# Preamble reordered: wv load and transposes moved first, bias products regrouped on TensorE, their semaphores and the PSUM bank of M block 3 reassigned

A Trainium2 kernel in raw Bass, reviewed for correctness before it was run.

## The reference

~~~python
import numpy as np
import jax
import jax.numpy as jnp
def _softmax(x, axis=-1):
    return jax.nn.softmax(x, axis=axis)
def _gelu(x):
    return jax.nn.gelu(x, approximate=True)
def _silu(x):
    return jax.nn.silu(x)
def _sigmoid(x):
    return jax.nn.sigmoid(x)
def _layernorm(x, axis=-1, eps=1e-05):
    m = jnp.mean(x, axis=axis, keepdims=True)
    v = jnp.var(x, axis=axis, keepdims=True)
    return (x - m) / jnp.sqrt(v + eps)
def _scatter_add(tgt, idx, src, axis=0):
    return tgt.at[idx].add(src)
def _segment_sum(src, seg, n):
    return jax.ops.segment_sum(src, seg, n)
kernel_name = 'mk_adj_preln_d1_adj_r2_d87f23'
def setup_inputs(seed: int=0):
    np.random.seed(seed)
    _w = jnp.asarray
    def _rec_inputs():
        import jax
        import jax.numpy as jnp
        _gk = jax.random.key(seed)
        x = -0.0002928 + 1 * jax.random.normal(jax.random.fold_in(_gk, 1), (4096, 512), jnp.float32)
        _a = jax.random.bernoulli(jax.random.fold_in(_gk, 2), 0.000976562, (4096, 4096))
        _a = jnp.logical_or(_a, jnp.swapaxes(_a, -1, -2))
        _a = jnp.logical_or(_a, jnp.eye(4096, dtype=bool))
        _af = _a.astype(jnp.float32)
        adj = _af
        return (x, adj)
    x, adj = _rec_inputs()
    def _L0_gnn_setup():
        import jax, jax.numpy as jnp
        import numpy as np
        import math
        SENT_DIM = 512
        N_SENT = 2048
        key = jax.random.key(seed)
        ks = jax.random.split(key, 8)
        D = SENT_DIM
        s = 1.0 / math.sqrt(D)
        return {'sent_embed': jax.random.normal(ks[0], (N_SENT, D), dtype=jnp.float32), 'adj_tensor': jax.random.randint(ks[1], (N_SENT, N_SENT), 0, 2).astype(jnp.float32), 'W_q': jax.random.uniform(ks[2], (D, D), jnp.float32, -s, s), 'b_q': jax.random.uniform(ks[3], (D,), jnp.float32, -s, s), 'W_k': jax.random.uniform(ks[4], (D, D), jnp.float32, -s, s), 'b_k': jax.random.uniform(ks[5], (D,), jnp.float32, -s, s), 'W_v': jax.random.uniform(ks[6], (D, D), jnp.float32, -s, s), 'b_v': jax.random.uniform(ks[7], (D,), jnp.float32, -s, s)}
    _L0_gnn_all = _L0_gnn_setup()
    _L0_gnn_in = {k: v for k, v in _L0_gnn_all.items() if k in ('W_q', 'b_q', 'W_k', 'b_k', 'W_v', 'b_v')}
    del _L0_gnn_all
    return {'x': x, 'adj': adj, 'L0_gnn_W_q': _L0_gnn_in['W_q'], 'L0_gnn_b_q': _L0_gnn_in['b_q'], 'L0_gnn_W_k': _L0_gnn_in['W_k'], 'L0_gnn_b_k': _L0_gnn_in['b_k'], 'L0_gnn_W_v': _L0_gnn_in['W_v'], 'L0_gnn_b_v': _L0_gnn_in['b_v']}
def reference(x, adj, L0_gnn_W_q, L0_gnn_b_q, L0_gnn_W_k, L0_gnn_b_k, L0_gnn_W_v, L0_gnn_b_v):
    import jax
    import jax.numpy as jnp
    def _L0_gnn_ref(sent_embed, adj_tensor, W_q, b_q, W_k, b_k, W_v, b_v):
        import jax, jax.numpy as jnp
        import numpy as np
        import math
        SENT_DIM = 512
        N_SENT = 2048
        q = sent_embed @ W_q.T + b_q
        k = sent_embed @ W_k.T + b_k
        v = sent_embed @ W_v.T + b_v
        scale = 1.0 / math.sqrt(sent_embed.shape[-1])
        z = scale * (q @ k.T)
        spare_z = z * adj_tensor
        spare_z = jnp.where(spare_z == 0.0, jnp.asarray(-10000.0, spare_z.dtype), spare_z)
        attn = jax.nn.softmax(spare_z, axis=1)
        out = attn @ v
        return jax.nn.relu(out)
    h = jnp.maximum(_layernorm(x, axis=-1), 0.0)
    x = x + _L0_gnn_ref(h, adj, L0_gnn_W_q, L0_gnn_b_q, L0_gnn_W_k, L0_gnn_b_k, L0_gnn_W_v, L0_gnn_b_v)
    return x
_drawn_inputs = setup_inputs
def setup_inputs(seed=0):
    import zlib
    import numpy as np
    out = dict(_drawn_inputs(seed))
    spreads = {}
    factors = {'L0_gnn_W_q': 5.579,
     'L0_gnn_b_q': 8.0,
     'L0_gnn_W_k': 5.623,
     'L0_gnn_b_k': 8.0,
     'L0_gnn_b_v': 3.31}
    for name, (base, spread) in spreads.items():
        noise = np.random.default_rng([zlib.crc32(name.encode()), seed]).standard_normal(out[name].shape)
        drawn = base * np.exp(spread * noise) if base else spread * noise
        out[name] = jnp.asarray(drawn.astype(out[name].dtype))
    for name, factor in factors.items():
        out[name] = (out[name] * factor).astype(out[name].dtype)
    return out
~~~

## The kernel before

This version passed the check below.

Parts that the change does not touch are left out, as marked.

~~~python
from contextlib import ExitStack
import concourse.bass as bass
from concourse import mybir
F32 = mybir.dt.float32
F16 = mybir.dt.float16
I32 = mybir.dt.int32
U32 = mybir.dt.uint32
ALU = mybir.AluOpType
ACT = mybir.ActivationFunctionType
AX_X = mybir.AxisListType.X
ABSMAX = bass.bass_isa.ReduceOp.absmax
P = 128
NODES = 4096
DIM = 512
KC = DIM // P
TILES = NODES // P
PAIR = 2
CHUNK = 512
CHUNKS = NODES // CHUNK
BLOCKS = CHUNK // P
BATCH = 2
BATCHES = CHUNKS // BATCH
SQ = 32
QUADS = P // SQ
QUARTERS = 4
GROUP = 4
GROUPS = TILES // GROUP
EPS = 1e-5
SCALE = 1.0 / DIM ** 0.5
MASKED = -10000.0
LOWEST = -3.0e38
TINY = 1e-30
EXPONENT = 0x7F800000
WARM_UPS = 9
HEADROOM = 16.0
P_SCALE = 16384.0
def adj_preln_attention(nc, x, adj, wq, bq, wk, bk, wv, bv, out):
    ctx = ExitStack()
    with ctx:
        def sb(name, shape, dt):
            return ctx.enter_context(nc.sbuf_tensor(name, shape, dt))
        def pb(name, shape, dt=F32):
            return ctx.enter_context(nc.psum_tensor(name, shape, dt))
        def sem(name):
            return ctx.enter_context(nc.semaphore(name))
# ... lines 46 to 58 left out
        tT_f32 = sb("tT_f32", [P, KC, P], F32)
        u_cols = sb("u_cols", [P, KC], F32)
        x_again = sb("x_again", [P, DIM], F32)
        o_rows = sb("o_rows", [P, DIM], F32)
# ... lines 63 to 74 left out
        mag = [mag_v, mag_m]
        mag_all = [sb("mag_all_v", [P, KC], F32), sb("mag_all_m", [P, KC + 1], F32)]
        top = [sb(f"top{k}", [P, 1], F32) for k in range(2)]
        up = [sb(f"up{k}", [P, 1], F32) for k in range(2)]
        up_inv = [sb(f"up_inv{k}", [P, 1], F32) for k in range(2)]
        gain = sb("gain", [P, 1], F32)
        neg_gain = sb("neg_gain", [P, 1], F32)
        gain_inv = sb("gain_inv", [P, 1], F32)
        masked_at = sb("masked_at", [P, 1], F32)
        out_gain = sb("out_gain", [P, 1], F32)
        bq_bk = sb("bq_bk", [P, 1], F32)
        b_cols = sb("b_cols", [P, 2, KC], F32)
        zeros = sb("zeros", [P, P], F32)
        stats = sb("stats", [P, GROUP, 6], F32)
        mean_var = sb("mean_var", [P, GROUP, 2], F32)
        mean = sb("mean", [P, TILES], F32)
        var_eps = sb("var_eps", [P, TILES], F32)
        root = sb("root", [P, TILES], F32)
        rstd = sb("rstd", [P, TILES], F32)
        newton = sb("newton", [P, GROUP], F32)
        half = KC * DIM
        wv_sb = ring[0][:, 0:half].rearrange("p (k n) -> p k n", k=KC)
        wk_sb = ring[0][:, half:2 * half].rearrange("p (k n) -> p k n", k=KC)
        wq_sb = ring[1][:, 0:half].rearrange("p (k n) -> p k n", k=KC)
        wvT = ring[1][:, half:2 * half].bitcast(F16).rearrange("p (s k n) -> p s k n", s=2, k=KC)
        wvT_hi, wvT_lo = wvT[:, 0], wvT[:, 1]
        w_all = penalty[0]
        dot_waste = penalty[1]
        def as_rows(pair):
            return pair.rearrange("p c s -> p (c s)").bitcast(F32)
        v_f32 = [as_rows(b[:, :, :]) for b in p_pair]
        normal = [as_rows(p_turned[0][:, u * CHUNK:(u + 1) * CHUNK, :]) for u in range(2)]
        m_f32 = [as_rows(pT_pair[d // 2][:, :, :, :].rearrange("p m c s -> p (m c) s")
                         [:, d % 2 * CHUNK:(d % 2 + 1) * CHUNK, :]) for d in range(KC)]
        bk_wide = normal[0].rearrange("p (k n) -> p k n", k=KC)
        z_bank = [pb(f"z{u}", [P, CHUNK]) for u in range(2)]
        p_bank = [pb(f"p{u}", [P, CHUNK]) for u in range(2)]
        o_bank = [pb(f"o{u}", [P, DIM]) for u in range(2)]
        tT_banks = pb("tT", [P, KC, PAIR * P])
        tT_bank = [tT_banks[:, b * KC // 2:(b + 1) * KC // 2, :].rearrange("p k n -> p (k n)") for b in range(2)]
        hT_bank = [b[:, :].rearrange("p (k n) -> p k n", k=KC) for b in p_bank]
        wvT_bank = hT_bank + [b.rearrange("p (k n) -> p k n", k=KC) for b in tT_bank]
        u_bank, w_bank, bq_bk_bank = o_bank[0][:, 0:KC], o_bank[1][:, :], z_bank[0][:, 0:1]
        m_bank = [z_bank[1][:, :], tT_bank[0], tT_bank[1], o_bank[0][:, :]]
        v_bank = z_bank
        wv_loaded = sem("wv_loaded")
        wq_loaded = sem("wq_loaded")
        wk_loaded = sem("wk_loaded")
        bias_loaded = sem("bias_loaded")
        bv_loaded = sem("bv_loaded")
        x_loaded = sem("x_loaded")
        x_back = sem("x_back")
        stored = sem("stored")
        ident_zero = sem("ident_zero")
        ident_ready = sem("ident_ready")
        zeros_ready = sem("zeros_ready")
        wvT_ready = sem("wvT_ready")
        wide_ready = sem("wide_ready")
        m_ready = sem("m_ready")
        bias_products_ready = sem("bias_products_ready")
        m_copied = sem("m_copied")
        u_copied = sem("u_copied")
        w_copied = sem("w_copied")
        bqbk_copied = sem("bqbk_copied")
        mag_ready = sem("mag_ready")
        mag_reduced = sem("mag_reduced")
        scale_seq = sem("scale_seq")
        scales_ready = sem("scales_ready")
        wvT_scaled_hi = sem("wvT_scaled_hi")
        wvT_scaled_lo = sem("wvT_scaled_lo")
        m_scaled_hi = sem("m_scaled_hi")
        m_scaled_lo = sem("m_scaled_lo")
        u_scaled = sem("u_scaled")
        stats_ready = sem("stats_ready")
        aggregated = sem("aggregated")
        var_ready = sem("var_ready")
        root_ready = sem("root_ready")
        inv_root = sem("inv_root")
        newton_seq = sem("newton_seq")
        rstd_ready = sem("rstd_ready")
        normed = sem("normed")
        hT_ready = sem("hT_ready")
        hT_hi_ready = sem("hT_hi_ready")
        hT_lo_ready = sem("hT_lo_ready")
        dots_done = sem("dots_done")
        v_ready = sem("v_ready")
        v_copied = sem("v_copied")
        v_lo_ready = sem("v_lo_ready")
        s_all_ready = sem("s_all_ready")
        tT_ready = sem("tT_ready")
        tT_copied = sem("tT_copied")
        tT_hi_ready = sem("tT_hi_ready")
        tT_lo_ready = sem("tT_lo_ready")
        s_tile_ready = sem("s_tile_ready")
        z_ready = sem("z_ready")
        scored = sem("scored")
        penalised = sem("penalised")
        masked = sem("masked")
        max_ready = sem("max_ready")
        p_ready = sem("p_ready")
        p_hi_ready = sem("p_hi_ready")
        p_lo_ready = sem("p_lo_ready")
        turned = sem("turned")
        moved_by_vector = sem("moved_by_vector")
        moved_by_scalar = sem("moved_by_scalar")
        pv_done = sem("pv_done")
        sum_ready = sem("sum_ready")
        inv_ready = sem("inv_ready")
        row_out_ready = sem("row_out_ready")
        o_scaled = sem("o_scaled")
        finished = sem("finished")
        adj_loaded = [[sem(f"adj_loaded{u}{q}") for q in range(QUARTERS)] for u in range(2)]
        class At:
            def __init__(self, half, u):
                self.half, self.u, self.n = half, u, half * 2 + u
            def back(self, k=1):
                d = self.u - k
                return At(self.half + d // 2, d % 2)
        def known(v):
            return isinstance(v, int)
        def tile_in(g, j):
            return At(g * (GROUP // 2) + j // 2, j % 2)
        def due(count):
            return not known(count) or count > 0
        def wide(ap3, n):
            if known(n):
                return ap3[:, :, n * P:(n + 1) * P]
            return ap3[:, :, bass.ds(n * P, P)]
        def cols(ap3, k, n):
            if known(n):
                return ap3[:, k, n * P:(n + 1) * P]
            return ap3[:, k, bass.ds(n * P, P)]
        def tile_of(ap3, n, a, b):
            if known(n):
                return ap3[:, n, a:b]
            return ap3[:, bass.ds(n, 1), a:b].rearrange("p o d -> p (o d)")
        def quadrant_moves(copy, u, targets):
            for p in targets:
                for q in range(QUADS):
                    src = p_turned[u][q * SQ:(q + 1) * SQ, :, :].rearrange(
                        "c (m b a) s -> c m b (a s)", m=BATCH * BLOCKS, b=QUADS)[:, :, p, :]
                    dst = pT_pair[u][p * SQ:(p + 1) * SQ, :, q * SQ:(q + 1) * SQ, :].rearrange(
                        "c m a s -> c m (a s)")
                    ins = copy(dst, src)
            return ins
        block = ctx.enter_context(nc.Block())
        @block.sync
        def _(sp):
            for j, b in enumerate((bq, bk)):
                sp.dma_start(b_cols[:, j, :], b.rearrange("(k p) -> p k", p=P),
                             allow_slow_non_contiguous=True).then_inc(bias_loaded, 16)
            sp.dma_start(wq_sb, wq.rearrange("(k p) n -> p k n", p=P)).then_inc(wq_loaded, 16)
            sp.dma_start(wv_sb, wv.rearrange("(k p) n -> p k n", p=P)).then_inc(wv_loaded, 16)
            sp.dma_start(wk_sb, wk.rearrange("(k p) n -> p k n", p=P)).then_inc(wk_loaded, 16)
            x_groups = x.rearrange("(g t p) d -> g p t d", t=GROUP, p=P)
            sp.dma_start(rows[:, 0:GROUP, :], x_groups[0]).then_inc(x_loaded, 16)
            with sp.Fori(1, GROUPS) as g:
                first = sp.snap(g * GROUP)
                sp.wait_ge(x_loaded, 16 * g)
                sp.dma_start(rows[:, bass.ds(first, GROUP), :],
                             x_groups[bass.ds(g, 1)].rearrange("o p t d -> (o p) t d")
                             ).then_inc(x_loaded, 16)
            sp.dma_start(bv_all[:, :], bv.rearrange("(o n) -> o n", o=1).partition_broadcast(P)
                         .rearrange("p o n -> p (o n)")).then_inc(bv_loaded, 16)
            def start(n):
                return n * P if known(n) else sp.snap(n * P)
            def load_adj(at, row, q):
                w = NODES // QUARTERS
                sp.dma_start(ring[at.u][:, q * w:(q + 1) * w],
                             adj[bass.ds(row, P), q * w:(q + 1) * w]).then_inc(adj_loaded[at.u][q], 16)
            sp.wait_ge(m_ready, KC)
            for q in range(QUARTERS):
                load_adj(At(0, 0), 0, q)
            def step(at, has_next=True, stores=True, prev=True, reload=True):
                row, row_back, row_next = start(at.n - 2), start(at.n - 1), start(at.n + 1)
                for q in range(QUARTERS):
                    if has_next:
                        if prev:
                            sp.wait_ge(p_ready, CHUNKS * at.back().n + 2 * q + 2)
                        load_adj(at.back(-1), row_next, q)
                    if q == 1 and stores:
                        done = at.back(2)
                        sp.wait_ge(finished, done.n + 1)
                        sp.dma_start(out[bass.ds(row, P), :], o_rows[:, :]).then_inc(stored, 16)
                    if q == 2 and reload:
                        m = at.back()
                        if due(m.n):
                            sp.wait_ge(finished, m.n)
                        sp.dma_start(x_again[:, :], x[bass.ds(row_back, P), :]).then_inc(x_back, 16)
            sp.wait_ge(v_ready, TILES)
            step(At(0, 0), prev=False, stores=False, reload=False)
            step(At(0, 1), stores=False)
            step(At(1, 0))
            step(At(1, 1))
            with sp.Fori(2, TILES // 2 - 1) as i:
                step(At(i, 0))
                step(At(i, 1))
            last = TILES // 2 - 1
            step(At(last, 0))
            step(At(last, 1), has_next=False)
            step(At(last + 1, 0), has_next=False)
            step(At(last + 1, 1), has_next=False, reload=False)
            sp.wait_ge(stored, 16 * TILES)
        @block.gpsimd
        def _(pool):
            nc.gpsimd.memset(ident[:, :], 0.0).then_inc(ident_zero, 1)
            nc.gpsimd.memset(zeros[:, :], 0.0).then_inc(zeros_ready, 1)
            pool.wait_ge(ident_zero, 1)
            nc.gpsimd.affine_select(out=ident[:, :], in_=ident[:, :], compare_op=ALU.not_equal, fill=1.0,
                                    base=0, pattern=[[-1, P]], channel_multiplier=1
                                    ).then_inc(ident_ready, 1)
            pool.wait_ge(mag_ready, 1)
            nc.gpsimd.partition_all_reduce(mag_all[0][:, :], mag[0][:, :], P, ABSMAX).then_inc(mag_reduced, 1)
            def low_v(at):
                pool.wait_ge(v_copied, at.n + 1)
                nc.gpsimd.tensor_tensor(tile_of(v_pair, at.n, DIM, 2 * DIM), v_f32[at.u][:, :],
                                        tile_of(v_pair, at.n, 0, DIM), ALU.subtract
                                        ).then_inc(v_lo_ready, 1)
            split = (GROUPS - 2) * GROUP // 2
            with pool.Fori(0, split) as i:
                low_v(At(i, 0))
                low_v(At(i, 1))
            pool.wait_ge(mag_ready, 2)
            nc.gpsimd.partition_all_reduce(mag_all[1][:, :], mag[1][:, :], P, ABSMAX).then_inc(mag_reduced, 1)
            with pool.Fori(split, TILES // 2) as i:
                low_v(At(i, 0))
                low_v(At(i, 1))
        @block.tensor
        def _(pe):
            pe.wait_ge(ident_ready, 1)
            for _ in range(WARM_UPS):
                pe.matmul(m_bank[0][:, 0:P], ident[:, :], ident[:, :], start=True, stop=True)
            pe.wait_ge(wide_ready, KC)
            pe.wait_ge(wq_loaded, 16)
            for e in range(KC):
                pe.matmul(w_bank, bk_wide[:, e, :], wq_sb[:, e, :], start=(e == 0), stop=(e == KC - 1))
            pe.wait_ge(wv_loaded, 16)
            for k in range(KC):
                for e in range(KC):
                    mm = pe.transpose(wvT_bank[k][:, e, :], wv_sb[:, e, k * P:(k + 1) * P], ident[:, :])
                mm.then_inc(wvT_ready, 1)
            for e in range(KC):
                pe.matmul(bq_bk_bank, bk_wide[:, e, :], b_cols[:, 0, e:e + 1],
                          start=(e == 0), stop=(e == KC - 1))
            pe.wait_ge(wk_loaded, 16)
            for d in range(KC):
                for e in range(KC):
                    mm = pe.matmul(u_bank[:, d:d + 1], wk_sb[:, e, d * P:(d + 1) * P], b_cols[:, 0, e:e + 1],
                                   start=(e == 0), stop=(e == KC - 1))
            mm.then_inc(bias_products_ready, 1)
            def product_m(d):
                if d == 1:
                    pe.wait_ge(wvT_scaled_lo, KC)
                if d == KC - 1:
                    pe.wait_ge(u_copied, 1)
                for e in range(KC):
                    mm = pe.matmul(m_bank[d], wq_sb[:, e, d * P:(d + 1) * P], wk_sb[:, e, :],
                                   start=(e == 0), stop=(e == KC - 1))
                mm.then_inc(m_ready, 1)
            def transpose_h(at):
                pe.wait_ge(normed, at.n + 1)
                if due(at.n - 1):
                    pe.wait_ge(hT_lo_ready, at.n - 1)
                for k in range(KC):
                    mm = pe.transpose(hT_bank[at.u][:, k, :], normal[at.u][:, k * P:(k + 1) * P],
                                      ident[:, :])
                mm.then_inc(hT_ready, 1)
            def project_v(at):
                pe.wait_ge(hT_lo_ready, at.n + 1)
                if due(at.n - 1):
                    pe.wait_ge(v_copied, at.n - 1)
                for k in range(KC):
                    for j, (a, b) in enumerate(((hT_hi, wvT_hi), (hT_hi, wvT_lo), (hT_lo, wvT_hi))):
                        mm = pe.matmul(v_bank[at.u][:, :], cols(a, k, at.n), b[:, k, :],
                                       start=(k == 0 and j == 0), stop=(k == KC - 1 and j == 2))
                mm.then_inc(v_ready, 1)
            def fold_t(pair, b):
                if b == 0 and known(pair) and pair == 0:
                    pe.wait_ge(m_scaled_lo, KC)
                if b == 0 and due(PAIR * pair):
                    pe.wait_ge(tT_copied, PAIR * pair)
                if known(pair):
                    span = slice(pair * PAIR * P, (pair + 1) * PAIR * P)
                else:
                    span = bass.ds(pair * (PAIR * P), PAIR * P)
                for d in range(b * KC // 2, (b + 1) * KC // 2):
                    for k in range(KC):
                        for j, (a, h) in enumerate(((m_hi, hT_hi), (m_hi, hT_lo), (m_lo, hT_hi))):
                            mm = pe.matmul(tT_banks[:, d, :], a[:, k, d * P:(d + 1) * P], h[:, k, span],
                                           start=(k == 0 and j == 0), stop=(k == KC - 1 and j == 2))
                if b == 1:
                    mm.then_inc(tT_ready, 1)
            def scores(at, c):
                if c == 0:
                    pe.wait_ge(tT_lo_ready, at.n + 1)
                if due(CHUNKS * at.n + c - 1):
                    pe.wait_ge(scored, CHUNKS * at.n + c - 1)
                if known(at.n) and at.n == 0 and c < 2:
                    pe.wait_ge(v_copied, TILES - 1 + c)
                span = slice(c * CHUNK, (c + 1) * CHUNK)
                for k in range(KC):
                    for j, (a, b) in enumerate(((tT_hi, hT_hi), (tT_hi, hT_lo), (tT_lo, hT_hi))):
                        mm = pe.matmul(z_bank[c % 2][:, :], a[at.u][:, k, :], b[:, k, span],
                                       start=(k == 0 and j == 0), stop=(k == KC - 1 and j == 2))
                mm.then_inc(z_ready, 1)
            def weigh_v(at, c):
                if c == 0 and known(at.n) and at.n == 0:
                    pe.wait_ge(v_lo_ready, TILES)
                if c == 0:
                    if due(at.n - 1):
                        pe.wait_ge(o_scaled, at.n - 1)
                if c % BATCH == 0:
                    pe.wait_ge(moved_by_vector, BATCHES * at.n + c // BATCH + 1)
                if c % BATCH == 0:
                    pe.wait_ge(moved_by_scalar, BATCHES * at.n + c // BATCH + 1)
                for b in range(BLOCKS):
                    j = c * BLOCKS + b
                    for s, (part, off) in enumerate(((0, 0), (0, DIM), (1, 0))):
                        mm = pe.matmul(o_bank[at.u][:, :], pT_pair[c // BATCH % 2][:, c % BATCH * BLOCKS + b, :, part],
                                       v_pair[:, j, off:off + DIM],
                                       start=(c == 0 and b == 0 and s == 0),
                                       stop=(c == CHUNKS - 1 and b == BLOCKS - 1 and s == 2))
                mm.then_inc(pv_done, 1)
            def step(at, own=True, prev=True, older=True, fold=True):
                for c in range(CHUNKS):
                    if own:
                        scores(at, c)
                    if c < 2 and at.u == PAIR - 1 and fold:
                        fold_t(at.half + 1, c)
                    if c < BATCH and older:
                        weigh_v(at.back(2), CHUNKS - BATCH + c)
                    if c >= BATCH and prev:
                        weigh_v(at.back(), c - BATCH)
            def group(g, fold=False):
                for j in range(GROUP):
                    at = tile_in(g, j)
                    if not (known(at.n) and at.n <= 1):
                        transpose_h(at)
                    if not (known(at.n) and at.n == 0):
                        project_v(at.back())
                    if fold and j >= GROUP - 2:
                        fold_t(0, j - (GROUP - 2))
            product_m(0)
            product_m(1)
            transpose_h(At(0, 0))
            product_m(2)
            transpose_h(At(0, 1))
            product_m(3)
            pe.wait_ge(bqbk_copied, 1)
            pe.wait_ge(m_copied, 1)
            group(0)
            with pe.Fori(1, GROUPS - 1) as g:
# ... lines 427 to 443 left out
        def _(act):
# ... lines 445 to 471 left out
            def copy_m(d):
                act.wait_ge(m_ready, d + 1)
                nc.scalar.copy(m_f32[d], m_bank[d]).then_inc(m_copied, 1)
            def group(g, roots=True, upper_m=False, lower_m=False):
                for j in range(GROUP):
# ... lines 477 to 547 left out
        def _(dve):
# ... lines 549 to 580 left out
                dve.wait_ge(inv_root, g + 1)
                v.tensor_tensor(newton[:, :], r, r, ALU.mult).then_inc(newton_seq, 1)
                dve.wait_ge(newton_seq, 2 * g + 1)
                v.scalar_tensor_tensor(out=newton[:, :], in0=newton[:, :], scalar=-0.5, in1=var_eps[:, span],
                                       op0=ALU.mult, op1=ALU.mult).then_inc(newton_seq, 1)
                dve.wait_ge(newton_seq, 2 * g + 2)
                v.scalar_tensor_tensor(out=r, in0=newton[:, :], scalar=1.5, in1=r,
                                       op0=ALU.add, op1=ALU.mult).then_inc(rstd_ready, 1)
            def normalise(at):
                n = slice(at.n, at.n + 1) if known(at.n) else bass.ds(at.n, 1)
                if due(at.n - 1):
                    dve.wait_ge(hT_ready, at.n - 1)
                if due(at.n - 1):
                    dve.wait_ge(dots_done, at.n - 1)
                v.tensor_scalar(normal[at.u][:, :], tile_of(rows, at.n, 0, DIM), mean[:, n], rstd[:, n],
                                ALU.subtract, ALU.mult).then_inc(normed, 1)
            def largest(dst, src):
                return v.tensor_reduce(dst, src, AX_X, ALU.max, apply_absolute_value=True)
            dve.wait_ge(zeros_ready, 1)
            dve.wait_ge(bias_loaded, 32)
            for k in range(KC):
                v.tensor_scalar(bk_wide[:, k, :], zeros[:, :], b_cols[:, 1, k:k + 1], None, ALU.add
                                ).then_inc(wide_ready, 1)
            dve.wait_ge(wv_loaded, 16)
            for k in range(KC):
                last = largest(mag_v[:, k:k + 1], wv_sb[:, k, :])
            last.then_inc(mag_ready, 1)
            magnitude(0)
            v.tensor_scalar(out_gain[:, :], up_inv[0][:, :], 1.0 / P_SCALE, None, ALU.mult)
            for k in range(KC):
                dve.wait_ge(wvT_scaled_hi, k + 1)
                v.scalar_tensor_tensor(out=wvT_lo[:, k, :], in0=flat(wvT_bank[k]), scalar=up[0][:, 0:1],
                                       in1=wvT_hi[:, k, :], op0=ALU.mult, op1=ALU.subtract
                                       ).then_inc(wvT_scaled_lo, 1)
            for g in range(2):
                dve.wait_ge(x_loaded, 16 * g + 16)
                for j in range(GROUP):
                    row_stats(GROUP * g + j, j)
                    dve.wait_ge(stats_ready, GROUP * g + j + 1)
                    aggregate(j)
                group_var(g)
            group_rstd(0)
            group_rstd(1)
            dve.wait_ge(bias_products_ready, 1)
            dve.wait_ge(rstd_ready, 2)
            normalise(At(0, 0))
            normalise(At(0, 1))
            v.tensor_copy(w_all[:, :], w_bank).then_inc(w_copied, 1)
            v.tensor_copy(bq_bk[:, :], bq_bk_bank).then_inc(bqbk_copied, 1)
            v.tensor_copy(u_cols[:, :], u_bank).then_inc(u_copied, 1)
            def row_dot(at):
                dve.wait_ge(normed, at.n + 1)
                if due(at.n):
                    dve.wait_ge(dots_done, at.n)
                at_n = slice(at.n, at.n + 1) if known(at.n) else bass.ds(at.n, 1)
                v.scalar_tensor_tensor(out=dot_waste[:, :], in0=normal[at.u][:, :], scalar=0.0,
                                       in1=w_all[:, :], op0=ALU.max, op1=ALU.mult,
                                       accum_out=s_all[:, at_n]).then_inc(dots_done, 1)
            def low_h(at):
                dve.wait_ge(hT_hi_ready, at.n + 1)
                v.scalar_tensor_tensor(out=wide(hT_lo, at.n), in0=hT_bank[at.u][:, :, :], scalar=0.0,
                                       in1=wide(hT_hi, at.n), op0=ALU.max, op1=ALU.subtract
                                       ).then_inc(hT_lo_ready, 1)
            def largest_m(k):
                dve.wait_ge(m_copied, k + 1)
                return largest(mag_m[:, k:k + 1], m_f32[k])
            def largest_u():
                link(largest(mag_m[:, KC:KC + 1], u_cols[:, :]))
                v.tensor_scalar(mag_m[:, KC:KC + 1], mag_m[:, KC:KC + 1], 1.0 / DIM, None, ALU.mult
                                ).then_inc(mag_ready, 1)
            def scale_m():
                magnitude(1)
                link(v.tensor_scalar(gain[:, :], up_inv[1][:, :], SCALE, None, ALU.mult))
                v.tensor_scalar(neg_gain[:, :], gain[:, :], -1.0, None, ALU.mult)
                link(v.reciprocal(gain_inv[:, :], gain[:, :]))
                v.tensor_scalar(masked_at[:, :], gain_inv[:, :], MASKED, None, ALU.mult)
                v.tensor_scalar(u_cols[:, :], u_cols[:, :], up[1][:, 0:1], None, ALU.mult
                                ).then_inc(u_scaled, 1)
            def low_m(k):
                dve.wait_ge(m_scaled_hi, k + 1)
                v.scalar_tensor_tensor(out=m_lo[:, k, :], in0=m_f32[k], scalar=up[1][:, 0:1],
                                       in1=m_hi[:, k, :], op0=ALU.mult, op1=ALU.subtract
                                       ).then_inc(m_scaled_lo, 1)
            def group(g, stats_too=True, roots=True, of_m=False, own_m=False, more=True):
                for j in range(GROUP):
                    at = tile_in(g, j)
                    if stats_too:
                        if j == 0:
                            dve.wait_ge(x_loaded, 16 * g + 48)
                        row_stats(at.n + 2 * GROUP, j)
                    if (j < GROUP - 1 or more) and not (known(at.n) and at.n == 0):
                        if j == GROUP - 1:
                            dve.wait_ge(rstd_ready, g + 2)
                        normalise(at.back(-1))
                    if not (known(at.n) and at.n <= 1):
                        low_h(at)
                    if stats_too:
                        dve.wait_ge(stats_ready, at.n + 2 * GROUP + 1)
                    row_dot(at)
                    if stats_too:
                        aggregate(j)
                    if j == 1 and roots:
                        group_rstd(g + 1)
                    if of_m and j < 2:
                        largest_m(2 * j)
                        largest_m(2 * j + 1)
                    if of_m and j == 1:
                        largest_u()
                    if of_m and j == GROUP - 1:
                        scale_m()
                    if own_m and j < 2:
# ... lines 692 to 695 left out
            def copy_t(at):
# ... lines 697 to 699 left out
                v.tensor_tensor(tT_f32[:, :, :], tT_banks[:, :, at.u * P:(at.u + 1) * P],
                                u_cols[:, :].unsqueeze(2).to_broadcast([P, KC, P]), ALU.add
                                ).then_inc(tT_copied, 1)
            def copy_s(at):
# ... lines 704 to 709 left out
            def mask(at, c):
# ... lines 711 to 715 left out
                if c % 2 == 0:
                    dve.wait_ge(adj_loaded[at.u][c // 2], 16 * at.half + 16)
                v.scalar_tensor_tensor(out=part, in0=z_bank[c % 2][:, :], scalar=s_tile[at.u][:, 0:1], in1=part,
                                       op0=ALU.add, op1=ALU.mult).then_inc(scored, 1)
                dve.wait_ge(scored, g + 1)
# ... lines 721 to 754 left out
                quadrant_moves(v.tensor_copy, m % 2, share).then_inc(moved_by_vector, 1)
            def row_gain(at):
                dve.wait_ge(p_ready, CHUNKS * at.n + CHUNKS)
                v.tensor_reduce(row_sum[:, :], sums[at.u][:, :], AX_X, ALU.add).then_inc(sum_ready, 1)
                dve.wait_ge(sum_ready, at.n + 1)
                v.reciprocal(row_inv[:, :], row_sum[:, :]).then_inc(inv_ready, 1)
                dve.wait_ge(inv_ready, at.n + 1)
                v.tensor_tensor(row_out[at.u][:, :], row_inv[:, :], out_gain[:, :], ALU.mult
                                ).then_inc(row_out_ready, 1)
            def finish(at):
                if due(16 * at.n):
                    dve.wait_ge(stored, 16 * at.n)
                dve.wait_ge(row_out_ready, at.n + 1)
                dve.wait_ge(pv_done, CHUNKS * at.n + CHUNKS)
                v.scalar_tensor_tensor(out=o_rows[:, :], in0=o_bank[at.u][:, :],
                                       scalar=row_out[at.u][:, 0:1], in1=bv_all[:, :],
                                       op0=ALU.mult, op1=ALU.add).then_inc(o_scaled, 1)
                dve.wait_ge(x_back, 16 * at.n + 16)
                dve.wait_ge(o_scaled, at.n + 1)
                v.scalar_tensor_tensor(out=o_rows[:, :], in0=o_rows[:, :], scalar=0.0,
                                       in1=x_again[:, :], op0=ALU.max, op1=ALU.add
                                       ).then_inc(finished, 1)
            def step(at, own=True, prev=True, fold=True, older=True, share=(2, 3)):
                for c in range(CHUNKS):
                    if c == 3 and fold:
                        copy_t(at.back(-1))
                        copy_s(at.back(-1))
                    if prev:
                        low_p(at.back(), c)
                        turn_p(at.back(), c)
                        if c % BATCH == BATCH - 1:
                            move_p(at.back(), c // BATCH, share)
                    if own:
                        mask(at, c)
                        if c == CHUNKS - 1:
                            finish_max(at)
                    if c == BATCH and own and older:
                        finish(at.back(2))
                    if c == 5 and fold:
                        low_t(at.back(-1))
                if prev:
                    row_gain(at.back())
            dve.wait_ge(w_copied, 1)
            dve.wait_ge(u_copied, 1)
            low_h(At(0, 0))
            low_h(At(0, 1))
            group(0, roots=False)
            with dve.Fori(1, GROUPS - 2) as g:
                group(g)
            group(GROUPS - 2, stats_too=False, of_m=True)
            group(GROUPS - 1, stats_too=False, roots=False, own_m=True, more=False)
            dve.wait_ge(u_scaled, 1)
            copy_t(At(0, 0))
            low_t(At(0, 0))
            dve.wait_ge(dots_done, TILES)
            v.tensor_scalar(s_all[:, :], s_all[:, :], bq_bk[:, 0:1], up[1][:, 0:1], ALU.add, ALU.mult
                            ).then_inc(s_all_ready, 1)
            dve.wait_ge(s_all_ready, 1)
            copy_s(At(0, 0))
            dve.wait_ge(bv_loaded, 16)
            dve.wait_ge(v_lo_ready, TILES)
            step(At(0, 0), prev=False, older=False)
            step(At(0, 1), older=False)
            step(At(1, 0))
            step(At(1, 1))
            with dve.Fori(2, TILES // 2 - 1) as i:
                step(At(i, 0))
                step(At(i, 1))
            last = TILES // 2 - 1
            step(At(last, 0))
            step(At(last, 1), fold=False)
            step(At(last + 1, 0), own=False, fold=False, share=(1, 2, 3))
            finish(At(last, 0))
            finish(At(last, 1))
_INS = ["x", "adj", "L0_gnn_W_q", "L0_gnn_b_q", "L0_gnn_W_k", "L0_gnn_b_k", "L0_gnn_W_v", "L0_gnn_b_v"]
def kernel(**inputs):
    import numpy as _np
    import concourse.bacc as _bacc
    from concourse import mybir as _mybir
    from concourse.bass_utils import run_bass_kernel_spmd as _run
    nc = _bacc.Bacc("TRN2", target_bir_lowering=False, num_devices=1)
    arrays, args = {}, []
    for name in _INS:
        a = _np.ascontiguousarray(inputs[name])
        arrays[f"in_{name}"] = a
        args.append(nc.dram_tensor(f"in_{name}", a.shape, _mybir.dt.from_np(a.dtype), kind="ExternalInput").ap())
    out = nc.dram_tensor("out", (NODES, DIM), F32, kind="ExternalOutput").ap()
# ... lines 842 to 845 left out
~~~

## The change

The change shortens the start of the kernel by loading `wv` first and running its transposes before the bias products, so that the scaling of `wvT` can begin earlier. The `bk` products (`w_bank` and `bq_bk_bank`) get their own semaphore, so the vector engine can start normalising without waiting for `wk`. The column product `u` is computed alongside each block of M inside `product_m` and copied out only when its magnitude is needed. `m_bank[3]` moves to `o_bank[1]`, so that `u` keeps `o_bank[0]` until it is copied.

~~~diff
--- before.py
+++ after.py
@@ -114,9 +114,9 @@
         tT_bank = [tT_banks[:, b * KC // 2:(b + 1) * KC // 2, :].rearrange("p k n -> p (k n)") for b in range(2)]
         hT_bank = [b[:, :].rearrange("p (k n) -> p k n", k=KC) for b in p_bank]
         wvT_bank = hT_bank + [b.rearrange("p (k n) -> p k n", k=KC) for b in tT_bank]
         u_bank, w_bank, bq_bk_bank = o_bank[0][:, 0:KC], o_bank[1][:, :], z_bank[0][:, 0:1]
-        m_bank = [z_bank[1][:, :], tT_bank[0], tT_bank[1], o_bank[0][:, :]]
+        m_bank = [z_bank[1][:, :], tT_bank[0], tT_bank[1], o_bank[1][:, :]]
         v_bank = z_bank
         wv_loaded = sem("wv_loaded")
         wq_loaded = sem("wq_loaded")
         wk_loaded = sem("wk_loaded")
@@ -130,9 +130,10 @@
         zeros_ready = sem("zeros_ready")
         wvT_ready = sem("wvT_ready")
         wide_ready = sem("wide_ready")
         m_ready = sem("m_ready")
-        bias_products_ready = sem("bias_products_ready")
+        bk_products_ready = sem("bk_products_ready")
+        u_ready = sem("u_ready")
         m_copied = sem("m_copied")
         u_copied = sem("u_copied")
         w_copied = sem("w_copied")
         bqbk_copied = sem("bqbk_copied")
@@ -219,13 +220,13 @@
             return ins
         block = ctx.enter_context(nc.Block())
         @block.sync
         def _(sp):
+            sp.dma_start(wv_sb, wv.rearrange("(k p) n -> p k n", p=P)).then_inc(wv_loaded, 16)
             for j, b in enumerate((bq, bk)):
                 sp.dma_start(b_cols[:, j, :], b.rearrange("(k p) -> p k", p=P),
                              allow_slow_non_contiguous=True).then_inc(bias_loaded, 16)
             sp.dma_start(wq_sb, wq.rearrange("(k p) n -> p k n", p=P)).then_inc(wq_loaded, 16)
-            sp.dma_start(wv_sb, wv.rearrange("(k p) n -> p k n", p=P)).then_inc(wv_loaded, 16)
             sp.dma_start(wk_sb, wk.rearrange("(k p) n -> p k n", p=P)).then_inc(wk_loaded, 16)
             x_groups = x.rearrange("(g t p) d -> g p t d", t=GROUP, p=P)
             sp.dma_start(rows[:, 0:GROUP, :], x_groups[0]).then_inc(x_loaded, 16)
             with sp.Fori(1, GROUPS) as g:
@@ -303,35 +304,35 @@
         def _(pe):
             pe.wait_ge(ident_ready, 1)
             for _ in range(WARM_UPS):
                 pe.matmul(m_bank[0][:, 0:P], ident[:, :], ident[:, :], start=True, stop=True)
-            pe.wait_ge(wide_ready, KC)
-            pe.wait_ge(wq_loaded, 16)
-            for e in range(KC):
-                pe.matmul(w_bank, bk_wide[:, e, :], wq_sb[:, e, :], start=(e == 0), stop=(e == KC - 1))
             pe.wait_ge(wv_loaded, 16)
             for k in range(KC):
                 for e in range(KC):
                     mm = pe.transpose(wvT_bank[k][:, e, :], wv_sb[:, e, k * P:(k + 1) * P], ident[:, :])
                 mm.then_inc(wvT_ready, 1)
+            pe.wait_ge(wide_ready, KC)
+            pe.wait_ge(wq_loaded, 16)
             for e in range(KC):
-                pe.matmul(bq_bk_bank, bk_wide[:, e, :], b_cols[:, 0, e:e + 1],
-                          start=(e == 0), stop=(e == KC - 1))
+                pe.matmul(w_bank, bk_wide[:, e, :], wq_sb[:, e, :], start=(e == 0), stop=(e == KC - 1))
+            for e in range(KC):
+                mm = pe.matmul(bq_bk_bank, bk_wide[:, e, :], b_cols[:, 0, e:e + 1],
+                               start=(e == 0), stop=(e == KC - 1))
+            mm.then_inc(bk_products_ready, 1)
             pe.wait_ge(wk_loaded, 16)
-            for d in range(KC):
-                for e in range(KC):
-                    mm = pe.matmul(u_bank[:, d:d + 1], wk_sb[:, e, d * P:(d + 1) * P], b_cols[:, 0, e:e + 1],
-                                   start=(e == 0), stop=(e == KC - 1))
-            mm.then_inc(bias_products_ready, 1)
             def product_m(d):
                 if d == 1:
                     pe.wait_ge(wvT_scaled_lo, KC)
                 if d == KC - 1:
-                    pe.wait_ge(u_copied, 1)
+                    pe.wait_ge(w_copied, 1)
                 for e in range(KC):
                     mm = pe.matmul(m_bank[d], wq_sb[:, e, d * P:(d + 1) * P], wk_sb[:, e, :],
                                    start=(e == 0), stop=(e == KC - 1))
                 mm.then_inc(m_ready, 1)
+                for e in range(KC):
+                    mm = pe.matmul(u_bank[:, d:d + 1], wk_sb[:, e, d * P:(d + 1) * P], b_cols[:, 0, e:e + 1],
+                                   start=(e == 0), stop=(e == KC - 1))
+                mm.then_inc(u_ready, 1)
             def transpose_h(at):
                 pe.wait_ge(normed, at.n + 1)
                 if due(at.n - 1):
                     pe.wait_ge(hT_lo_ready, at.n - 1)
@@ -379,8 +380,9 @@
                 mm.then_inc(z_ready, 1)
             def weigh_v(at, c):
                 if c == 0 and known(at.n) and at.n == 0:
                     pe.wait_ge(v_lo_ready, TILES)
+                    pe.wait_ge(u_copied, 1)
                 if c == 0:
                     if due(at.n - 1):
                         pe.wait_ge(o_scaled, at.n - 1)
                 if c % BATCH == 0:
@@ -620,15 +622,14 @@
                     aggregate(j)
                 group_var(g)
             group_rstd(0)
             group_rstd(1)
-            dve.wait_ge(bias_products_ready, 1)
+            dve.wait_ge(bk_products_ready, 1)
             dve.wait_ge(rstd_ready, 2)
             normalise(At(0, 0))
             normalise(At(0, 1))
             v.tensor_copy(w_all[:, :], w_bank).then_inc(w_copied, 1)
             v.tensor_copy(bq_bk[:, :], bq_bk_bank).then_inc(bqbk_copied, 1)
-            v.tensor_copy(u_cols[:, :], u_bank).then_inc(u_copied, 1)
             def row_dot(at):
                 dve.wait_ge(normed, at.n + 1)
                 if due(at.n):
                     dve.wait_ge(dots_done, at.n)
@@ -644,8 +645,11 @@
             def largest_m(k):
                 dve.wait_ge(m_copied, k + 1)
                 return largest(mag_m[:, k:k + 1], m_f32[k])
             def largest_u():
+                dve.wait_ge(u_ready, KC)
+                v.tensor_copy(u_cols[:, :], u_bank).then_inc(u_copied, 1)
+                dve.wait_ge(u_copied, 1)
                 link(largest(mag_m[:, KC:KC + 1], u_cols[:, :]))
                 v.tensor_scalar(mag_m[:, KC:KC + 1], mag_m[:, KC:KC + 1], 1.0 / DIM, None, ALU.mult
                                 ).then_inc(mag_ready, 1)
             def scale_m():
@@ -794,9 +798,8 @@
                         low_t(at.back(-1))
                 if prev:
                     row_gain(at.back())
             dve.wait_ge(w_copied, 1)
-            dve.wait_ge(u_copied, 1)
             low_h(At(0, 0))
             low_h(At(0, 1))
             group(0, roots=False)
             with dve.Fori(1, GROUPS - 2) as g:
~~~

## The check

The check is the build for the chip, then a run in the instruction-level simulator with its race detector on. The run must end, and the outputs must be finite and agree with the reference within bounds. The ways it can end:

A. it passes
B. a data race: two accesses to the same memory (SBUF, PSUM or DRAM) that nothing orders, a PSUM bank conflict among them
C. a semaphore race: a wait that different increments can meet, or an increment or clear that is not ordered with a wait and can change what the wait sees
D. deadlock or hang: instructions wait on each other for ever, whether the build finds the cycle, the simulator stops, or the run times out
E. NaN or inf turns up in an output or on the way
F. wrong values: finite, but they differ from the reference by more than the check allows
G. a read of memory that was never written or still holds another tile's data, or an access out of bounds
H. the build refuses the kernel: no space, an operand or instruction that the hardware rules do not allow, or a check of the builder such as low-precision accumulation
I. the chip stops the program with an error

## The review, before the run

**wk_sb in ring[0] (least trust).** `wk_sb` is `ring[0][:, half:2 * half]`, with `half` = 4·512 = 2048, so it occupies columns 2048 to 4095. The first adjacency load, `load_adj(At(0, 0), 0, q)`, writes `ring[0]` in quarters of 1024 columns. Quarters 2 and 3 therefore overwrite exactly `wk_sb`. The only guard on that load is `sp.wait_ge(m_ready, KC)`.

In the old version every `u` matmul was issued before `product_m(0)`. The fourth `m_ready` increment then implied that all reads of `wk_sb` were finished.

In the new version `product_m(d)` does `mm.then_inc(m_ready, 1)` first. It then issues four more matmuls with `wk_sb[:, e, d * P:(d + 1) * P]` as the stationary operand, ending in `mm.then_inc(u_ready, 1)`. For d = 3, `m_ready` reaches 4 while four reads of `wk_sb[:, e, 384:512]` are still to come:
- e = 0 and 1 read ring columns 2432–2559 and 2944–3071, which quarter 2 writes.
- e = 2 and 3 read columns 3456–3583 and 3968–4095, which quarter 3 writes.

A search for another edge finds none. SP's earlier waits are only on `x_loaded`, raised by its own DMAs. SP never waits on `u_ready` or `u_copied` before this load, and the PE never waits on `adj_loaded`. The DMA write and the last `u` reads are unordered. In practice the four one-column matmuls probably finish before the DMA lands, so the values may be right. A detector that goes by ordering still has grounds to report it. The guard needed is `u_ready >= KC`.

**o_bank[0] (u_bank).** The PE writes four columns, each group closed before the next `start`. The vector engine reads after `dve.wait_ge(u_ready, KC)`. The next writer, `weigh_v` of tile 0, now waits for `u_copied`. Safe.

**o_bank[1] (w_bank, then m_bank[3]).** `w` is read after `bk_products_ready`, and `product_m(3)` waits for `w_copied`. ScalarE copies M out. The first `weigh_v` into this bank comes after `fold_t` waited for `m_scaled_lo`, which depends on all four M copies. Safe.

**z_bank[0] (bq_bk).** It is copied before `project_v` through `bqbk_copied`, as before. z_bank[1] holds the warm-ups and then M block 0, all on the PE in order. Safe.

**tT banks.** The wvT transposes precede M blocks 1 and 2, which follow `pe.wait_ge(wvT_scaled_lo, KC)`. Safe.

**bk_wide (aliases normal[0]).** `normalise(At(0, 0))` overwrites it after `bk_products_ready`. That increment sits on the last `bq_bk` matmul, after the `w` matmuls. `u` does not read `bk_wide`. Safe.

**b_cols.** The PE reaches it after `wide_ready`, which VectorE raises after `bias_loaded` 32. The later `u` reads are covered, and nothing writes `b_cols` again.

**u_cols.** It is now written in `largest_u`, with a wait on `u_copied` before the reduction. Scaling and `copy_t` come later. No earlier reader is visible.

**Counts and deadlock.** `u_ready` gets 4 increments against a wait for 4, all from one engine. `bk_products_ready` and `u_copied` get one each. The PE finishes all `product_m` calls before the groups, so `largest_u` in group 6 cannot block it. `product_m(3)` needs `w_copied`, which VectorE issues after two `normalise` calls that depend on the bk products, x and the earlier wv transposes and scaling, not on any `product_m`. No cycle.

**Semaphores, shapes, numerics.** There is one net extra semaphore, the operands keep their shapes, and the same sums are formed. The wv DMA move only changes order among independent loads.

Chances: A 8%, B 86%, C 1%, D 2%, E 0.5%, F 1%, G 0.5%, H 0.5%, I 0.5%.

Forecast: B

## The result

The version failed with a data race.

~~~text
RaceCondition: Single-core race (core 0)
WRITE(ring0) without proper synchronization with prior op READ(ring0) which is PE instruction #70, but this WRITE is only synchronized with PE instructions through #69. The current op is SDMA packets on HWDGE queue of SP (qSPDynamicHW) engines 0,1,2,3,4,5,6,7,8,9,10,11,12,13,14,15 (#16 on engine 0).
Prior Instruction I-445 :  PE Matmult out=[dt.float32@o0_set+3:[[512, 128], [1, 1]]] in=[dt.float32@b_cols_set:[[8, 128], [1, 1]], dt.float32@ring0_set+2432:[[4096, 128], [1, 128]]] start_tensor_calc=True stop_tensor_calc=False tile_size=(128, 128) tile_position=(0, 0) 
Current Instruction I-85 :  SP DMACopy out=[dt.float32@ring0_set+2048:[[4096, 128], [1, 1024]]] in=[dt.float32@in_adj_set+2048:[[4096, 128], [1, 1024]]] queue=qSPDynamicHW mode=Copy oob_is_err=True cce_op=AluOpType.bypass single_packet=False ant_dge_precooked=True  update:S[adj_loaded02]+=16
~~~

## The repair

A later version passed the same check. Against the failing version:

~~~diff
--- before.py
+++ after.py
@@ -237,19 +237,19 @@
                              ).then_inc(x_loaded, 16)
             sp.dma_start(bv_all[:, :], bv.rearrange("(o n) -> o n", o=1).partition_broadcast(P)
                          .rearrange("p o n -> p (o n)")).then_inc(bv_loaded, 16)
             def start(n):
                 return n * P if known(n) else sp.snap(n * P)
             def load_adj(at, row, q):
                 w = NODES // QUARTERS
                 sp.dma_start(ring[at.u][:, q * w:(q + 1) * w],
                              adj[bass.ds(row, P), q * w:(q + 1) * w]).then_inc(adj_loaded[at.u][q], 16)
-            sp.wait_ge(m_ready, KC)
+            sp.wait_ge(u_ready, KC)
             for q in range(QUARTERS):
                 load_adj(At(0, 0), 0, q)
             def step(at, has_next=True, stores=True, prev=True, reload=True):
                 row, row_back, row_next = start(at.n - 2), start(at.n - 1), start(at.n + 1)
                 for q in range(QUARTERS):
                     if has_next:
                         if prev:
                             sp.wait_ge(p_ready, CHUNKS * at.back().n + 2 * q + 2)
                         load_adj(at.back(-1), row_next, q)
~~~

## Why

The fault lies in where the new `u` matmuls sit relative to the semaphore that SP trusts.

`wk_sb` is `ring[0][:, half:2 * half]` with `half = KC * DIM` = 2048, so it fills columns 2048 to 4095 of `ring0`. SP refills the same buffer with adjacency rows in quarters of 1024 columns. The only guard on the first refill is `sp.wait_ge(m_ready, KC)`.

Before the change, all `u` matmuls were issued ahead of `product_m(0)`. Matmuls complete in program order (the Trainium skill, "TensorE: Matmul & The Clock Gate"). The fourth `m_ready` increment therefore implied that every read of `wk_sb` was over.

After the change, `product_m(d)` issues `mm.then_inc(m_ready, 1)` on its fourth M matmul. It then issues four more matmuls that read `wk_sb[:, e, d * P:(d + 1) * P]`. For d = 3 those four reads come after the increment that releases SP.

The message matches this count of PE matmuls and transposes:
- 9 warm-ups and 16 wv transposes reach #25, and the `w` and `bq_bk` products take it to #33.
- `product_m(0)` and `product_m(1)`, eight matmuls each, reach #49.
- `transpose_h(At(0, 0))` reaches #53, `product_m(2)` #61, and `transpose_h(At(0, 1))` #65.
- In `product_m(3)` the M matmuls are #66 to #69, and the `u` matmuls are #70 to #73.

SP is thus synchronised "through #69", the last M matmul, and #70 is the first `u` matmul for d = 3, e = 0. Its stationary operand starts at 2048 + 0·512 + 3·128 = 2432, the printed `ring0_set+2432`. Its output is `o0_set+3`, which is `u_bank` column 3. The write starts at `ring0_set+2048` with 1024 columns and raises `adj_loaded02`, which makes it quarter 2. It covers columns 2432 to 2559.

By the same arithmetic #71 also meets quarter 2, and #72 and #73 meet quarter 3. The message names only the pair with #70. Quarters 0 and 1 lie below column 2048 and do not touch `wk_sb`.

The repair is one line: SP now waits on `sp.wait_ge(u_ready, KC)`. The fourth `u_ready` increment is attached to #73, the last `u` matmul of d = 3 and the last PE read of `wk_sb` in the printed code. All earlier M and `u` matmuls precede it in PE order. The new wait therefore also covers everything the old one did for the PE. This is a real ordering edge between the last reader and the overwriting DMA, and not a way of silencing the detector. The later version passed the same check.

The other parts of the failing change stayed in the repaired version and are not the cause. These are the move of `m_bank[3]` to `o_bank[1]`, the earlier `wv` load and transposes, `bk_products_ready`, the later copy of `u_cols`, and the new `u_copied` wait in `weigh_v`.

Issuing the `u` matmuls before the M matmuls inside `product_m`, with the old SP wait kept, should also remove the race (not run).

The evidence does not settle whether the values would have been wrong in the failing version, because only the race is reported.

## On a chip

The hazard exists on a chip too: no semaphore keeps the adjacency DMA from overwriting `wk` while the last `u` matmuls read it, and a lost race would put adjacency values into `u` with no error. The skill pages give about 0.6 µs to a first byte on the HWDGE path, against about 107 ns to load each 128-column stationary operand and an issue floor of about 25 ns per matmul. By those figures the four reads may finish first, with little margin, but the figures are not a guarantee and no chip run is shown.

## The review in hindsight

The review was right on letter, buffer and mechanism. The deciding step was to place `wk_sb` at columns 2048 to 4095, overlay the 1024-column quarters of `load_adj`, and ask which PE reads come after the increment that SP waits for. Its sentence "For d = 3, `m_ready` reaches 4 while four reads of `wk_sb[:, e, 384:512]` are still to come" is what the tool reports as #70 against #69. Its first column range, 2432–2559 in quarter 2, is the reported pair. The guard it proposed, `u_ready >= KC`, is the repair.

It also kept two questions apart: whether the DMA would win in time, and whether anything orders it. It based the forecast on the second. No real flaw in the reasoning shows.

## What to carry to other kernels

When reads of a buffer move in program order, list every semaphore another engine uses to reclaim that buffer. Check that each one is still raised by the last reader, or by a later instruction whose increment covers that read. A count that once meant "all reads done" only because those reads were issued earlier stops meaning it when they move behind the increment, even if the wait itself is untouched. Follow aliases down to column ranges, since the overwriting DMA may use another name for the same bytes.
